# A change to a kernel

A Trainium2 kernel in raw Bass. Each change is traced through the code before it is run; then its result is given, and at the end why.

## The inputs

From the reference program:

~~~python
kernel_name = 'mk_rec_standalone_d1_rec_r8_24cf80'
~~~

The reference program's inputs, by name, type and shape:

~~~text
r_target_item: int32 [256, 2]
r_hist_item: int32 [256, 200, 2]
r_neg_hist_item: int32 [256, 200, 2]
r_hist_valid_lens: int32 [256]
r_sparse_feature: int32 [256, 8]
L0_rec_dense_feature: float32 [256, 16]
L0_rec_emb: float32 [12500, 32]
L0_rec_gru_wih: float32 [192, 64]
L0_rec_gru_whh: float32 [192, 64]
L0_rec_gru_bih: float32 [192]
L0_rec_gru_bhh: float32 [192]
L0_rec_augru_wih: float32 [192, 64]
L0_rec_augru_whh: float32 [192, 64]
L0_rec_augru_bih: float32 [192]
L0_rec_augru_bhh: float32 [192]
L0_rec_att_w1: float32 [256, 64]
L0_rec_att_b1: float32 [64]
L0_rec_att_w2: float32 [64, 16]
L0_rec_att_b2: float32 [16]
L0_rec_att_w3: float32 [16, 1]
L0_rec_att_b3: float32 [1]
L0_rec_bn_gamma: float32 [336]
L0_rec_bn_beta: float32 [336]
L0_rec_dnn_w1: float32 [336, 256]
L0_rec_dnn_b1: float32 [256]
L0_rec_dnn_w2: float32 [256, 128]
L0_rec_dnn_b2: float32 [128]
L0_rec_out_w: float32 [128, 1]
L0_rec_out_b: float32 [1]
~~~

## The kernel

This version passes the check below. Parts that the changes do not touch are left out, as marked.

~~~python
from contextlib import ExitStack
import concourse.bass as bass
from concourse import mybir
F32 = mybir.dt.float32
BF16 = mybir.dt.bfloat16
I32 = mybir.dt.int32
U32 = mybir.dt.uint32
ALU = mybir.AluOpType
ACT = mybir.ActivationFunctionType
AX = mybir.AxisListType
B, T, E, V = 256, 200, 32, 12500
D = 2 * E
HALF = D
P = 128
NSP = 8
ND = 16
HID1, HID2 = 256, 128
ATT1, ATT2 = 64, 16
BN_EPS = 1e-5
MASKED = 1e9
UN = 8
BODIES = T // UN
SLOTS = 2 * T + UN
MISC = 2 + NSP + 1
IDX = 2 * T
R_, Z_, N_ = 0, 1, 2
GRU, AUG = 0, 1
def build_dien(nc, lens_row, lens_col, ints, dense, emb, gate_w, gate_b, att_w1, att_b1, att_w2, att_b2,
               att_w3, att_b3, bn_par, w1, b1, w2, b2, out_w, out_b, out):
    ctx = ExitStack()
    with ctx:
        def sb(name, shape, dt=F32):
            return ctx.enter_context(nc.sbuf_tensor(name, shape, dt))
        def bank(name):
            return ctx.enter_context(nc.psum_tensor(name, [P, 512], F32))
        def sem(name):
            return ctx.enter_context(nc.semaphore(name))
        slot_x = sb("slot_x", [P, SLOTS, D])
        hist_a = sb("hist_a", [P, UN + 1 + T + 2, D])
        fetched = sb("fetched", [P, UN, D])
        slot_idx = sb("slot_idx", [P, 2 * T, 2], U32)
        stage_idx = sb("stage_idx", [P, UN, 2], U32)
        misc_idx = sb("misc_idx", [P, 2, 2 + NSP], U32)
        spare = [(UN + 1 + 3) * D]
        def early(shape, dt=F32, rows_=P):
            n = 1
            for k in shape:
                n *= k
            words = n if dt != BF16 else n // 2
            flat = hist_a[:, :, :].rearrange("p k d -> p (k d)")[0:rows_, spare[0]:spare[0] + words]
            spare[0] += words
            assert spare[0] <= (UN + 1 + T) * D
            flat = flat if dt == F32 else flat.bitcast(dt)
            return flat if len(shape) == 1 else flat.rearrange("p (a b) -> p a b", a=shape[0])
# ... lines 55 to 67 left out
        iota_p = sb("iota_p", [P, 1])
# ... lines 69 to 72 left out
        ends = sb("ends", [P, 2])
        ends_i = sb("ends_i", [1, 2], I32)
        ends_f = sb("ends_f", [1, 2])
        gate_open = sb("gate_open", [P, 1])
        table_call = sb("table_call", [P, 1])
        ident = sb("ident", [P, P])
        ones_b = sb("ones_b", [P, P], BF16)
        gw = sb("gw", [P, 12, P])
        minus_r = sb("minus_r", [P, P])
# ... lines 82 to 105 left out
        att_bc = sb("att_bc", [P, 2 * UN, 2 * D])
        r_t = sb("r_t", [P, 2 * D])
        z_t = sb("z_t", [P, 2 * D])
        az_t = sb("az_t", [P, 2 * D])
        m_t = sb("m_t", [P, 2 * D])
        n_t = sb("n_t", [P, 2 * D])
        v_t = sb("v_t", [P, 2 * D])
        keep_t = sb("keep_t", [P, 2 * D])
        state = sb("state", [P, 2, 2 * D])
# ... lines 115 to 135 left out
        bank_r = [bank(f"bank_r{q}") for q in range(2)]
        bank_z = [bank(f"bank_z{q}") for q in range(2)]
        bank_n = [bank(f"bank_n{q}") for q in range(2)]
# ... lines 139 to 141 left out
        att_dram = nc.dram_tensor("att_dram", [2, 2, 2 * T + UN, D], F32, kind="Internal").ap()
# ... lines 143 to 153 left out
        s_stage = sem("s_stage")
        s_pair = [sem(f"s_pair{p}") for p in range(4)]
        s_target = sem("s_target")
        s_sparse = sem("s_sparse")
        s_turned = sem("s_turned")
        s_filed = sem("s_filed")
# ... lines 160 to 166 left out
        s_zero_b = sem("s_zero_b")
# ... lines 168 to 181 left out
        s_pd = [sem(f"s_pd{c}") for c in range(2)]
        s_bc = sem("s_bc")
        s_bc_both = sem("s_bc_both")
        s_stored = sem("s_stored")
        s_spt = sem("s_spt")
        s_feat = sem("s_feat")
        s_dt = sem("s_dt")
# ... lines 189 to 212 left out
                self.keep_ok = sem(f"{name}_keep_ok")
                self.v_ok = sem(f"{name}_v_ok")
        alone = Steps("alone")
        beside = Steps("beside")
        both = Steps("both")
        def cols(tile, pair, off=0, u=0):
            if not pair:
                return tile[:, off + u % 2 * D:off + (u % 2 + 1) * D]
            four = tile[:, off:off + 4 * D].rearrange("p (k d) -> p k d", d=D)
            return four[:, 0:4:3, :] if u % 2 == 0 else four[:, 1:3, :]
        def own(tile, pair):
            return tile[:, :].rearrange("p (c d) -> p c d", d=D) if pair else tile[:, 0:D]
        def blocks(tile, first, n):
            flat = tile[:, :, :].rearrange("p k d -> p (k d)")
            return flat[:, bass.ds(limited(first * D, 0, flat.shape[1] - n * D), n * D)]
        def b_slot(top, u):
            return top - 1 - u
        def pair_of_states(c, base, u):
            return blocks(hist_a, base + (UN + 1 + u), 2) if c == 0 else blocks(slot_x, b_slot(base, u + 1), 2)
        def pair_of_inputs(c, base, u):
            return blocks(slot_x, base + u, 2) if c == 0 else blocks(slot_x, b_slot(base, u + 1), 2)
        def bounds(eng):
            eng.wait_ge(s_bounds, 1)
            slots = eng.value_load(ends_i[0:1, 0:1], min_val=T + UN, max_val=2 * T)
            steps = eng.value_load(ends_i[0:1, 1:2], min_val=1, max_val=T)
            n_slots = eng.snap((slots + (UN - 1)) >> 3)
            n_b = eng.snap((steps + (UN - 1)) >> 3)
            return n_slots, n_b
        def limited(value, low, high):
            return value if isinstance(value, int) else value.with_bounds(min_val=low, max_val=high)
        block = ctx.enter_context(nc.Block())
        @block.sync
        def _(sp):
# ... lines 246 to 271 left out
            def save_att(c):
                flat = att_dram[c, :, 0:T, :]
                sp.wait_ge(s_ptc[c], 1)
                n = 0
                for k in range(4):
                    row, left = k * P, min(P, 2 * T - k * P)
                    while left:
                        s, t0 = row // T, row % T
                        m = min(left, T - t0)
                        at = row - k * P
                        sp.dma_start(flat[s, t0:t0 + m, :], prob_t[at:at + m, k, :]).then_inc(s_pd[c], 16)
                        row, left, n = row + m, left - m, n + 1
                sp.wait_ge(s_pd[c], 16 * n)
            def load_att(c, first, at, landed):
                for s in range(2):
                    src = att_dram[c, s, bass.ds(first, UN), :].rearrange("(a t) d -> a t d", a=1)
                    sp.dma_start(att_bc[s * D:(s + 1) * D, bass.ds(at, UN), c * D:(c + 1) * D],
                                 src.to_broadcast([D, UN, D])).then_inc(landed, 16)
# ... lines 290 to 293 left out
            with sp.Fori(0, n_b) as i:
                first = held(sp, "first", (i + 1) * UN, UN, T + UN)
                at = held(sp, "at", ((i + 1) & 1) * UN, 0, UN)
                sp.wait_ge(beside.az_ok, i * UN + 1)
                sp.wait_ge(s_bc, i * 32 + 32)
                load_att(0, first, at, s_bc)
            save_att(1)
            first = held(sp, "first_a", n_b * UN, UN, T)
            sp.wait_ge(beside.az_ok, n_b * UN)
            sp.wait_ge(s_bc, n_b * 32 + 32)
            load_att(0, first, 0, s_bc_both)
            load_att(1, 0, 0, s_bc_both)
# ... lines 306 to 318 left out
        def _(pool):
# ... lines 320 to 333 left out
            def gather(dst, idx):
                return nc.gpsimd.indirect_dma_start(
                    out=dst, out_offset=None, in_=emb[:, :],
                    in_offset=bass.IndirectOffsetOnAxis(ap=idx, axis=0))
            flat_idx = slot_idx[:, :, :].rearrange("p k f -> p (k f)")
            def fetch_half(i, k, first):
                if not first:
                    pool.wait_ge(s_pair[2 * k], i * 64)
                    pool.wait_ge(s_pair[2 * k + 1], i * 64)
                nc.gpsimd.tensor_copy(stage_idx[:, :, :].rearrange("p k f -> p (k f)")[:, k * UN:(k + 1) * UN],
                                      flat_idx[:, bass.ds(i * (2 * UN) + k * UN, UN)]).then_inc(s_stage, 1)
                pool.wait_ge(s_stage, i * 2 + (k + 1))
                if not first:
                    pool.wait_ge(s_turned, i * 2 + (k - 1))
                nc.gpsimd.tensor_tensor(gate_open[:, :], iota_p[:, :], iota_p[:, :], ALU.add)
                for q in range(4):
                    for f in range(2):
                        slot = 4 * k + q
                        gather(fetched[:, slot, f * E:(f + 1) * E],
                               stage_idx[:, slot, f:f + 1]).then_inc(s_pair[slot // 2], 16)
            pool.wait_ge(s_table, 1)
            fetch_half(0, 0, True)
            fetch_half(0, 1, True)
            for c in range(2):
                for f in range(2):
                    gather(target[:, c, f * E:(f + 1) * E], misc_idx[:, c, f:f + 1]).then_inc(s_target, 16)
            n_slots, n_b = bounds(pool)
            with pool.Fori(1, n_slots) as i:
                i = pool.snap(limited(i, 1, 2 * BODIES - 1))
                fetch_half(i, 0, False)
                fetch_half(i, 1, False)
            with pool.Fori(0, n_b) as i:
                base = pool.snap(i * UN)
                top = pool.snap(limited(n_slots * UN - base, UN, 2 * T))
                for u in range(UN):
                    pool.wait_ge(beside.state_ok, base + (u + 2))
                    nc.gpsimd.tensor_copy(blocks(slot_x, b_slot(top, u), 1),
                                          state[:, (u + 1) % 2, D:2 * D]).then_inc(s_stored, 1)
            for c in range(2):
                for f in range(NSP):
                    gather(sparse[:, c, f * E:(f + 1) * E], misc_idx[:, c, 2 + f:3 + f]).then_inc(s_sparse, 16)
        @block.tensor
        def _(pe):
# ... lines 377 to 396 left out
            def turn(m, k, q):
                pe.wait_ge(s_pair[2 * k + q], m * 64 + 64)
                if q == 0 and not (isinstance(m, int) and m == 0):
                    pe.wait_ge(s_filed, m * 8 + (4 * k - 3))
                pair = fetched[:, 4 * k + 2 * q:4 * k + 2 * q + 2, :].rearrange("p k d -> p (k d)")
                done = nc.tensor.transpose(turn_bank[k][:, P * q:P * (q + 1)], pair, ident[:, :])
                if q == 1:
                    done.then_inc(s_turned, 1)
            def seed(to, off, c, bias, w, x):
                at = off + c * P
                mm(to[:, at:at + P], bias_w[:, bias, :], ones_b[:, :], start=at == 0, stop=w is None,
                   skip_group_check=True)
                if w is not None:
                    mm(to[:, at:at + P], gw[:, w, :], x, start=False, stop=True, skip_group_check=True)
            def seed_rz(q, kind, c, x):
                seed(bank_r[q], 0, c, 4 * kind + R_, 6 * kind + R_, x)
                seed(bank_z[q], 0, c, 4 * kind + Z_, 6 * kind + Z_, x)
            def seed_n(q, kind, c, x):
                seed(bank_n[q], 0, c, 4 * kind + 2, 6 * kind + N_, x)
                seed(bank_n[q], 4 * D, c, 4 * kind + 3, None, None)
            def add_state(to, off, c, u, w, h):
                if c is None:
                    dst = cols(to, True, off, u)
                else:
                    at = off + c * P + (u % 2 if c == 0 else 1 - u % 2) * D
                    dst = to[:, at:at + D]
                return mm(dst, w, h, start=False, stop=True, skip_group_check=True)
            def att_layer1(c, base, p, n1):
                pe.wait_ge(s_qh[c], n1)
                pe.wait_ge(s_a1[c], n1)
                to = bank_1[:, 0:P]
                mm(to, aw1[:, 1, :], pair_of_states(c, base, 2 * p), start=True, stop=False)
                mm(to, aw1[:, 3, :], qh[:, p % 2, :, :], start=False, stop=True).then_inc(s_l1[c], 1)
            def att_layer2(c, p, n1, body1):
                pe.wait_ge(s_a1[c], n1 + 1)
                if p == 0:
                    pe.wait_ge(s_sc[c], body1)
                mm(bank_2[:, 0:P], aw2[:, p, :], att1[:, :], start=p == 0, stop=p == 3,
                   skip_group_check=True).then_inc(s_l2[c], 1)
            def att_layer3(c, body1):
                pe.wait_ge(s_a2[c], body1)
                mm(bank_2[:, P:P + 8], att2[:, :], aw3[:, :], start=True, stop=True,
                   skip_group_check=True).then_inc(s_l3[c], 1)
            def att_extras(c, base, i, u):
                if u % 2 == 0:
                    att_layer1(c, base, u // 2, i * 4 + (u // 2 + 1))
                else:
                    att_layer2(c, u // 2, i * 4 + (u // 2 + 1), i + 1)
                if u == UN - 1:
                    att_layer3(c, i + 1)
# ... lines 447 to 466 left out
            def phase1(i, turning):
                base = pe.snap(i * UN) if not isinstance(i, int) else i * UN
                for u in range(UN):
                    q, t1 = u // 2 % 2, base + (u + 1)
                    pe.wait_ge(alone.state_ok, t1)
                    h = blocks(hist_a, base + (UN + u), 1)
                    add_state(bank_r[0], 0, 0, u, gw[:, 3 + R_, :], h).then_inc(alone.r_mm, 1)
                    add_state(bank_n[q], 4 * D, 0, u, gw[:, 3 + N_, :], h).then_inc(alone.n_mm, 1)
                    add_state(bank_z[0], 0, 0, u, gw[:, 3 + Z_, :], h).then_inc(alone.z_mm, 1)
                    if turning and u % 2:
                        turn(i + 1, u // 4, u // 2 % 2)
                    att_extras(0, base - UN, i, u)
# ... lines 479 to 500 left out
            def att_turn(c):
                pe.wait_ge(s_prob[c], 1)
                flat = prob[:, :, :].rearrange("p s t -> p (s t)")
                for k in range(4):
                    n = min(P, 2 * T - k * P)
                    last = nc.tensor.transpose(bank_2[0:n, k * D:(k + 1) * D], flat[:, k * P:k * P + n],
                                               ident[0:D, 0:D])
                last.then_inc(s_pt[c], 1)
# ... lines 509 to 511 left out
               skip_group_check=True).then_inc(s_l3[1], 1)
            pe.wait_ge(alone.state_ok, T + 1)
            pe.wait_ge(s_filed, n_slots * 8 + 1)
            def seed_chain(q, kind, c, x):
                seed_rz(q, kind, c, x)
                seed_n(q, kind, c, x)
            first_top = limited(n_slots * UN, T + UN, 2 * T)
            seed_chain(0, AUG, 0, pair_of_states(0, 0, 0))
            seed_chain(0, GRU, 1, pair_of_inputs(1, first_top, 0))
            pe.wait_ge(s_zero_b, 1)
            with pe.Fori(0, n_b) as i:
                base = pe.snap(i * UN)
                top = pe.snap(limited(n_slots * UN - base, UN, 2 * T))
                for u in range(UN):
                    q = u // 2 % 2
                    pe.wait_ge(beside.state_ok, base + (u + 1))
                    for to, off, g, done in ((bank_r, 0, R_, beside.r_mm), (bank_n, 4 * D, N_, beside.n_mm),
                                             (bank_z, 0, Z_, beside.z_mm)):
                        add_state(to[q], off, 0, u, gw[:, 6 + 3 + g, :], state[:, u % 2, 0:D])
                        add_state(to[q], off, 1, u, gw[:, 3 + g, :], state[:, u % 2, D:2 * D]).then_inc(done, 1)
                    if u % 2 == 0:
                        seed_chain(1 - q, AUG, 0, pair_of_states(0, base, u + 2))
                    else:
                        seed_chain(1 - q, GRU, 1, pair_of_inputs(1, top, u + 1))
                    if u == 0:
                        pe.wait_ge(s_stored, base + 2)
                    att_extras(1, top + UN, i, u)
            top = pe.snap(limited(n_slots * UN - n_b * UN, 0, 2 * T))
            pe.wait_ge(s_stored, n_b * UN + 2)
            for u in range(UN):
                att_extras(1, top + UN, n_b, u)
            done = pe.snap(limited(n_b * UN, UN, T))
            first = pe.snap(sp_min(pe, "first_pair", done, T - UN))
            pe.wait_ge(beside.n_ok, n_b * UN)
            seed_chain(0, AUG, 0, pair_of_states(0, first, 0))
            seed_chain(0, AUG, 1, pair_of_inputs(1, first_top, 0))
            att_turn(1)
            n_rest = pe.snap(sp_max(pe, BODIES - n_b, n_b))
            with pe.Fori(0, n_rest) as i:
# ... lines 551 to 553 left out
                for u in range(UN):
                    q, t1 = u // 2 % 2, begun + (u + 1)
                    pe.wait_ge(both.keep_ok, t1)
                    add_state(bank_r[q], 0, None, u, minus_r[:, :], keep_t[:, :])
                    pe.wait_ge(both.v_ok, t1)
                    add_state(bank_r[q], 0, None, u, gw[:, 9 + R_, :], v_t[:, :]).then_inc(both.r_mm, 1)
                    pe.wait_ge(both.state_ok, t1)
                    h = state[:, u % 2, :]
                    add_state(bank_n[q], 4 * D, None, u, gw[:, 9 + N_, :], h).then_inc(both.n_mm, 1)
                    add_state(bank_z[q], 0, None, u, gw[:, 9 + Z_, :], h).then_inc(both.z_mm, 1)
                    if u % 2 == 0:
                        seed_chain(1 - q, AUG, 0, pair_of_states(0, base, u + 2))
                    else:
                        seed_chain(1 - q, AUG, 1, pair_of_inputs(1, top, u + 1))
            pe.wait_ge(s_sparse, 16 * 2 * NSP)
            pe.wait_ge(s_ptc[1], 1)
            for c in range(2):
# ... lines 571 to 593 left out
        def _(act):
            A = nc.scalar.activation
            def file_piece(m, k, n):
                e, s = n // 2, n % 2
                if n == 0:
                    act.wait_ge(s_turned, m * 2 + (k + 1))
                src = turn_bank[k][e * D:(e + 1) * D, 0:2 * P].rearrange("p (q c) -> p q c", q=2)[:, :, s * D:(s + 1) * D]
                dst = slot_x[s * D:(s + 1) * D, bass.ds(m * UN + (4 * k + e), 2, step=2), :]
                A(dst, src, ACT.Copy).then_inc(s_filed, 1)
            def sig_r(s, bank_, u, pair, t1):
                act.wait_ge(s.r_mm, t1)
                A(own(r_t, pair), cols(bank_, pair, 0, u), ACT.Sigmoid).then_inc(s.r_ok, 1)
            def sig_z(s, bank_, u, pair, t1):
                act.wait_ge(s.z_mm, t1)
                A(own(z_t, pair), cols(bank_, pair, 0, u), ACT.Sigmoid).then_inc(s.z_ok, 1)
            def tanh(s, bank_, u, pair, t1):
                act.wait_ge(s.pre_ok, t1)
                A(own(n_t, pair), cols(bank_, pair, 0, u), ACT.Tanh).then_inc(s.n_ok, 1)
            def att_relu1(c, i, p):
                n1 = i * 4 + (p + 1)
                act.wait_ge(s_l1q[c], n1)
                act.wait_ge(s_l2[c], n1)
                A(att1[:, :], bank_1[:, 0:P], ACT.Relu).then_inc(s_a1[c], 1)
            def att_relu2(c, i):
                act.wait_ge(s_l2[c], i * 4 + 5)
                A(att2[:, :], bank_2[:, 0:P], ACT.Relu, bias=ab2[:, :]).then_inc(s_a2[c], 1)
            def load_gate_functions():
                A(table_call[:, :], iota_p[:, :], ACT.Sigmoid)
# ... lines 622 to 666 left out
            def exps(c):
                act.wait_ge(s_max[c], 1)
                for s in range(2):
                    last = A(prob[:, s, :], score[c][:, s, 2 * UN:], ACT.Exp, bias=smx[:, s:s + 1],
                             accum_out=ssum[:, s:s + 1])
                last.then_inc(s_exp[c], 1)
                load_gate_functions()
            exps(0)
            with act.Fori(0, n_b) as i:
                base = act.snap(i * UN)
                for u in range(UN):
                    q, t1 = u // 2 % 2, base + (u + 1)
                    sig_r(beside, bank_r[q], u, True, t1)
                    if u % 2:
                        att_relu1(1, i, u // 2)
                    sig_z(beside, bank_z[q], u, True, t1)
                    tanh(beside, bank_n[q], u, True, t1)
                    if u == UN - 1:
                        att_relu2(1, i)
            for p in range(4):
# ... lines 687 to 705 left out
        def _(dve):
            v = nc.vector
            count = [0]
            def link(ins):
                count[0] += 1
                ins.then_inc(s_dve, 1)
                dve.wait_ge(s_dve, count[0])
# ... lines 713 to 756 left out
                                     from_b[:, 0:T, f], ALU.subtract))
                link(v.tensor_tensor(rows[:, f, 0:T], rows[:, f, 0:T], keep_a, ALU.mult))
                link(v.tensor_tensor(slot_idx[:, 0:T, f], rows[:, f, 0:T], from_b[:, 0:T, f], ALU.add))
            v.tensor_copy(slot_idx[:, T:, :].rearrange("p k f -> p (k f)"),
                          from_b[:, T:, :].rearrange("p k f -> p (k f)")).then_inc(s_table, 1)
            dve.wait_ge(s_weights, 128)
            v.memset(bias_w[:, :, :].rearrange("p g c -> p (g c)").bitcast(F32), 0.0)
# ... lines 764 to 790 left out
            v.memset(feat[2][0:D, :], 0.0)
            v.memset(mv[:, :, :], 0.0)
            v.memset(state[:, 0, :], 0.0)
            v.memset(att_bc[:, :, D:2 * D], 1.0)
            first_counts = [s_filed, s_stored, s_stored, alone.state_ok, beside.state_ok]
            for c in range(2):
                first_counts += [s_qh[c], s_a1[c], s_l2[c]]
            for k, free in enumerate(first_counts):
# ... lines 799 to 804 left out
            def sums(s, bank_, u, pair, t1):
                dve.wait_ge(s.r_ok, t1)
                dve.wait_ge(s.n_mm, t1)
                v.tensor_tensor(own(m_t, pair), cols(bank_, pair, 4 * D, u), own(r_t, pair),
                                ALU.mult).then_inc(s.mul_ok, 1)
                dve.wait_ge(s.mul_ok, t1)
                v.tensor_tensor(cols(bank_, pair, 0, u), own(m_t, pair), cols(bank_, pair, 0, u),
                                ALU.add).then_inc(s.pre_ok, 1)
            def kept(s, n, w, before, t1):
                return v.scalar_tensor_tensor(keep_t[:, 0:n], w[:, 0:n], -1.0, before, ALU.add,
                                              ALU.mult).then_inc(s.keep_ok, 1)
            def new_state(s, n, w, after, t1, lead):
                dve.wait_ge(s.n_ok, t1)
                v.tensor_tensor(v_t[:, 0:n], w[:, 0:n], n_t[:, 0:n], ALU.mult).then_inc(s.v_ok, 1)
                dve.wait_ge(s.v_ok, t1 + lead)
                dve.wait_ge(s.keep_ok, t1 + lead)
                v.tensor_tensor(after, v_t[:, 0:n], keep_t[:, 0:n], ALU.subtract).then_inc(s.state_ok, 1)
            def pair_step(s, u, flip, t1, lead):
                sums(s, bank_n[u // 2 % 2], u, True, t1)
                dve.wait_ge(s.z_ok, t1)
                a = blocks(att_bc, flip * (UN * 2) + 2 * u, 2)
                v.tensor_tensor(az_t[:, :], z_t[:, :], a, ALU.mult).then_inc(s.az_ok, 1)
                dve.wait_ge(s.az_ok, t1)
                kept(s, 2 * D, az_t, state[:, u % 2, :], t1)
                if s is beside:
                    dve.wait_ge(s_stored, t1)
                new_state(s, 2 * D, az_t, state[:, (u + 1) % 2, :], t1, lead)
            def att_query(c, base, p):
                twice = query[c][:, :].rearrange("p (o d) -> p o d", o=1).to_broadcast([P, 2, D])
                v.tensor_tensor(qh[:, p % 2, :, :], twice,
                                pair_of_states(c, base, 2 * p).rearrange("p (o d) -> p o d", o=2),
                                ALU.mult).then_inc(s_qh[c], 1)
            def file_scores(c, i):
                dve.wait_ge(s_l3[c], i + 1)
                src = bank_2[:, P:P + 8].rearrange("p (g s) -> p s g", s=2)
                for e in range(2):
                    at = e if c == 0 else 1 - e
                    to = limited(i * UN + at, 0, UN + T + at)
                    last = v.tensor_copy(score[c][:, :, bass.ds(to, 4, step=2)], src[e * D:(e + 1) * D])
                last.then_inc(s_sc[c], 1)
            def att_add_query(c, i, p):
                twice = hq[c][:, :].rearrange("p (o d) -> p o d", o=1).to_broadcast([P, 2, D])
                to = bank_1[:, 0:P].rearrange("p (o d) -> p o d", o=2)
                dve.wait_ge(s_l1[c], i * 4 + (p + 1))
                v.tensor_tensor(to, to, twice, ALU.add).then_inc(s_l1q[c], 1)
            def att_extras(c, base, i, u):
                back, here = base
                if u % 2 == 0:
                    att_add_query(c, i, u // 2)
                if u == 1:
                    file_scores(c, i)
                if u % 2 and u < UN - 1:
                    att_query(c, back, (u + 1) // 2)
                if u == UN - 1 and here is not None:
                    att_query(c, here, 0)
            def phase1(i):
                base = dve.snap(i * UN) if not isinstance(i, int) else i * UN
                for u in range(UN):
                    t1 = base + (u + 1)
                    sums(alone, bank_n[u // 2 % 2], u, False, t1)
                    dve.wait_ge(alone.z_ok, t1)
                    kept(alone, D, z_t, blocks(hist_a, base + (UN + u), 1), t1)
                    new_state(alone, D, z_t, blocks(hist_a, base + (UN + 1 + u), 1), t1, 0)
                    if u == UN - 1:
                        dve.wait_ge(alone.state_ok, base + 3)
                    att_extras(0, (base - UN, base), i, u)
# ... lines 871 to 899 left out
            with dve.Fori(0, n_b) as i:
                base = dve.snap(i * UN)
                top = dve.snap(limited(n_slots * UN - base, UN, 2 * T))
                flip = dve.snap(i & 1)
                dve.wait_ge(s_bc, i * 32 + 32)
                for u in range(UN):
                    pair_step(beside, u, flip, base + (u + 1), 0)
                    if u == UN - 1:
                        dve.wait_ge(s_stored, base + 4)
                    att_extras(1, (top + UN, top), i, u)
            top = dve.snap(limited(n_slots * UN - n_b * UN, 0, 2 * T))
            for u in range(UN):
                att_extras(1, (top + UN, None), n_b, u)
            file_scores(1, n_b + 1)
            dve.wait_ge(s_stored, n_b * UN + 2)
            dve.wait_ge(beside.state_ok, n_b * UN + 1)
            link(v.memset(state[:, 0, D:2 * D], 0.0))
            v.tensor_copy(v_t[:, :], state[:, 0, :]).then_inc(both.v_ok, 1)
            v.memset(keep_t[:, :], 0.0).then_inc(both.keep_ok, 1)
# ... lines 919 to 921 left out
            with dve.Fori(0, n_rest) as i:
                begun = dve.snap(i * UN)
                flip = dve.snap(i & 1)
                dve.wait_ge(s_bc_both, i * 64 + 64)
                for u in range(UN):
                    pair_step(both, u, flip, begun + (u + 1), 1)
            dve.wait_ge(s_spt, 1)
            dve.wait_ge(both.state_ok, n_rest * UN + 1)
            for c in range(2):
# ... lines 931 to 953 left out
def held(eng, name, value, low, high):
    out = eng.alloc_register(name)
    eng.reg_mov(out, eng.to_reg(value))
    return bass.RuntimeValue.of_register_unchecked(out, min_val=low, max_val=high)
def sp_max(eng, a, b):
    out = eng.alloc_register("larger")
    eng.reg_alu(out, eng.to_reg(a), eng.to_reg(b), ALU.max)
    return bass.RuntimeValue.of_register_unchecked(out, min_val=BODIES // 2, max_val=BODIES)
def sp_min(eng, name, a, b):
    out = eng.alloc_register(name)
    eng.reg_alu(out, eng.to_reg(a), b, ALU.min)
    return bass.RuntimeValue.of_register_unchecked(out, min_val=0, max_val=b)
def _twice(w):
    import numpy as np
    n, m = w.shape
    o = np.zeros((2 * n, 2 * m), w.dtype)
    o[:n, :m] = w
    o[n:, m:] = w
    return o
def kernel(**inputs):
# ... lines 974 to 1024 left out
    aps = [nc.dram_tensor(k, a.shape, mybir.dt.from_np(a.dtype), kind="ExternalInput").ap()
           for k, a in arrays.items()]
    out = nc.dram_tensor("out", (1, B), F32, kind="ExternalOutput").ap()
# ... lines 1028 to 1031 left out
~~~

## The check

Each version is built for the chip and then run in the instruction-level simulator with its race detector on. The run must end, and the outputs must be finite and agree with the reference within bounds. A version can fail by a data race, a semaphore race, a deadlock, NaN or inf, wrong values, a read of memory that it has not written, or a refusal by the build. The simulator fills memory that was never written with NaN and refuses most reads of bytes that still belong to an earlier tile. The race detector takes semaphore waits and drains, with what follows from them, as order. Queue order serves between TensorE's matmuls and transposes, except in the row-tile case below; on another engine it does not order a compute instruction's write after an earlier compute instruction's read, whatever the distance. It also counts as data races, when nothing orders them, two engines on one PSUM bank and 32-partition quadrant, reads included; two matmuls from different row tiles of one tiling mode into one bank and quadrant; and two Pool instructions in which different Q7 cores both read or both write the same 16 partitions, the cores being counted from each operand's start partition. A wait on an engine's compute instruction covers its earlier compute instructions. Most reads of SBUF or PSUM bytes last written under another tensor's name are refused, padding included.

## Change 1, to the kernel above

~~~diff
--- before.py
+++ after.py
@@ -38,7 +38,7 @@
         slot_x = sb("slot_x", [P, SLOTS, D])
         hist_a = sb("hist_a", [P, UN + 1 + T + 2, D])
         fetched = sb("fetched", [P, UN, D])
-        slot_idx = sb("slot_idx", [P, 2 * T, 2], U32)
+        slot_idx = sb("slot_idx", [P, 2 * T + 2, 2], U32)
         stage_idx = sb("stage_idx", [P, UN, 2], U32)
         misc_idx = sb("misc_idx", [P, 2, 2 + NSP], U32)
         spare = [(UN + 1 + 3) * D]
@@ -73,8 +73,8 @@
         ends = sb("ends", [P, 2])
         ends_i = sb("ends_i", [1, 2], I32)
         ends_f = sb("ends_f", [1, 2])
-        gate_open = sb("gate_open", [P, 1])
         table_call = sb("table_call", [P, 1])
+        past_stage = sb("past_stage", [P, 1])
         ident = sb("ident", [P, P])
         ones_b = sb("ones_b", [P, P], BF16)
         gw = sb("gw", [P, 12, P])
@@ -182,7 +182,6 @@
         s_pd = [sem(f"s_pd{c}") for c in range(2)]
         s_bc = sem("s_bc")
         s_bc_both = sem("s_bc_both")
-        s_stored = sem("s_stored")
         s_spt = sem("s_spt")
         s_feat = sem("s_feat")
         s_dt = sem("s_dt")
@@ -213,13 +212,17 @@
                 self.keep_ok = sem(f"{name}_keep_ok")
                 self.v_ok = sem(f"{name}_v_ok")
         alone = Steps("alone")
-        beside = Steps("beside")
+        aug_a = Steps("aug_a")
+        gru_b = Steps("gru_b")
         both = Steps("both")
         def cols(tile, pair, off=0, u=0):
             if not pair:
                 return tile[:, off + u % 2 * D:off + (u % 2 + 1) * D]
             four = tile[:, off:off + 4 * D].rearrange("p (k d) -> p k d", d=D)
             return four[:, 0:4:3, :] if u % 2 == 0 else four[:, 1:3, :]
+        def chain_cols(c, off, u):
+            at = off + (u % 2 if c == 0 else 1 - u % 2) * D
+            return slice(at, at + D)
         def own(tile, pair):
             return tile[:, :].rearrange("p (c d) -> p c d", d=D) if pair else tile[:, 0:D]
         def blocks(tile, first, n):
@@ -294,12 +297,12 @@
             with sp.Fori(0, n_b) as i:
                 first = held(sp, "first", (i + 1) * UN, UN, T + UN)
                 at = held(sp, "at", ((i + 1) & 1) * UN, 0, UN)
-                sp.wait_ge(beside.az_ok, i * UN + 1)
+                sp.wait_ge(aug_a.az_ok, i * UN + 1)
                 sp.wait_ge(s_bc, i * 32 + 32)
                 load_att(0, first, at, s_bc)
             save_att(1)
             first = held(sp, "first_a", n_b * UN, UN, T)
-            sp.wait_ge(beside.az_ok, n_b * UN)
+            sp.wait_ge(aug_a.az_ok, n_b * UN)
             sp.wait_ge(s_bc, n_b * 32 + 32)
             load_att(0, first, 0, s_bc_both)
             load_att(1, 0, 0, s_bc_both)
@@ -336,39 +339,36 @@
                     out=dst, out_offset=None, in_=emb[:, :],
                     in_offset=bass.IndirectOffsetOnAxis(ap=idx, axis=0))
             flat_idx = slot_idx[:, :, :].rearrange("p k f -> p (k f)")
-            def fetch_half(i, k, first):
+            staged = stage_idx[:, :, :].rearrange("p k f -> p (k f)")
+            def stage(i, p):
+                nc.gpsimd.tensor_copy(staged[:, 4 * p:4 * p + 4],
+                                      flat_idx[:, bass.ds(i * (2 * UN) + 4 * p, 4)]).then_inc(s_stage, 1)
+            def fetch_pair(i, p, first):
+                nxt, j = (p + 1) % 4, i + (p + 1) // 4
                 if not first:
-                    pool.wait_ge(s_pair[2 * k], i * 64)
-                    pool.wait_ge(s_pair[2 * k + 1], i * 64)
-                nc.gpsimd.tensor_copy(stage_idx[:, :, :].rearrange("p k f -> p (k f)")[:, k * UN:(k + 1) * UN],
-                                      flat_idx[:, bass.ds(i * (2 * UN) + k * UN, UN)]).then_inc(s_stage, 1)
-                pool.wait_ge(s_stage, i * 2 + (k + 1))
-                if not first:
-                    pool.wait_ge(s_turned, i * 2 + (k - 1))
-                nc.gpsimd.tensor_tensor(gate_open[:, :], iota_p[:, :], iota_p[:, :], ALU.add)
-                for q in range(4):
+                    pool.wait_ge(s_turned, i * 4 + (p - 3))
+                if not first or p == 3:
+                    pool.wait_ge(s_pair[nxt], j * 64)
+                pool.wait_ge(s_stage, i * 4 + (p + 1))
+                stage(j, nxt)
+                for slot in (2 * p, 2 * p + 1):
                     for f in range(2):
-                        slot = 4 * k + q
                         gather(fetched[:, slot, f * E:(f + 1) * E],
-                               stage_idx[:, slot, f:f + 1]).then_inc(s_pair[slot // 2], 16)
+                               stage_idx[:, slot, f:f + 1]).then_inc(s_pair[p], 16)
             pool.wait_ge(s_table, 1)
-            fetch_half(0, 0, True)
-            fetch_half(0, 1, True)
+            stage(0, 0)
+            for p in range(4):
+                fetch_pair(0, p, True)
             for c in range(2):
                 for f in range(2):
                     gather(target[:, c, f * E:(f + 1) * E], misc_idx[:, c, f:f + 1]).then_inc(s_target, 16)
             n_slots, n_b = bounds(pool)
             with pool.Fori(1, n_slots) as i:
                 i = pool.snap(limited(i, 1, 2 * BODIES - 1))
-                fetch_half(i, 0, False)
-                fetch_half(i, 1, False)
-            with pool.Fori(0, n_b) as i:
-                base = pool.snap(i * UN)
-                top = pool.snap(limited(n_slots * UN - base, UN, 2 * T))
-                for u in range(UN):
-                    pool.wait_ge(beside.state_ok, base + (u + 2))
-                    nc.gpsimd.tensor_copy(blocks(slot_x, b_slot(top, u), 1),
-                                          state[:, (u + 1) % 2, D:2 * D]).then_inc(s_stored, 1)
+                for p in range(4):
+                    fetch_pair(i, p, False)
+            pool.wait_ge(s_stage, n_slots * 4 + 1)
+            nc.gpsimd.tensor_tensor(past_stage[:, :], iota_p[:, :], iota_p[:, :], ALU.add)
             for c in range(2):
                 for f in range(NSP):
                     gather(sparse[:, c, f * E:(f + 1) * E], misc_idx[:, c, 2 + f:3 + f]).then_inc(s_sparse, 16)
@@ -400,26 +400,22 @@
                     pe.wait_ge(s_filed, m * 8 + (4 * k - 3))
                 pair = fetched[:, 4 * k + 2 * q:4 * k + 2 * q + 2, :].rearrange("p k d -> p (k d)")
                 done = nc.tensor.transpose(turn_bank[k][:, P * q:P * (q + 1)], pair, ident[:, :])
-                if q == 1:
-                    done.then_inc(s_turned, 1)
-            def seed(to, off, c, bias, w, x):
-                at = off + c * P
+                done.then_inc(s_turned, 1)
+            def seed(to, at, bias, w, x):
                 mm(to[:, at:at + P], bias_w[:, bias, :], ones_b[:, :], start=at == 0, stop=w is None,
                    skip_group_check=True)
                 if w is not None:
                     mm(to[:, at:at + P], gw[:, w, :], x, start=False, stop=True, skip_group_check=True)
-            def seed_rz(q, kind, c, x):
-                seed(bank_r[q], 0, c, 4 * kind + R_, 6 * kind + R_, x)
-                seed(bank_z[q], 0, c, 4 * kind + Z_, 6 * kind + Z_, x)
-            def seed_n(q, kind, c, x):
-                seed(bank_n[q], 0, c, 4 * kind + 2, 6 * kind + N_, x)
-                seed(bank_n[q], 4 * D, c, 4 * kind + 3, None, None)
-            def add_state(to, off, c, u, w, h):
-                if c is None:
-                    dst = cols(to, True, off, u)
-                else:
-                    at = off + c * P + (u % 2 if c == 0 else 1 - u % 2) * D
-                    dst = to[:, at:at + D]
+            def seed_rz(q, kind, at, x):
+                seed(bank_r[q], at, 4 * kind + R_, 6 * kind + R_, x)
+                seed(bank_z[q], at, 4 * kind + Z_, 6 * kind + Z_, x)
+            def seed_n(q, kind, at, x):
+                seed(bank_n[q], at, 4 * kind + 2, 6 * kind + N_, x)
+                seed(bank_n[q], 4 * D + at, 4 * kind + 3, None, None)
+            def seed_all(q, kind, at, x):
+                seed_rz(q, kind, at, x)
+                seed_n(q, kind, at, x)
+            def add_state(dst, w, h):
                 return mm(dst, w, h, start=False, stop=True, skip_group_check=True)
             def att_layer1(c, base, p, n1):
                 pe.wait_ge(s_qh[c], n1)
@@ -470,9 +466,9 @@
                     q, t1 = u // 2 % 2, base + (u + 1)
                     pe.wait_ge(alone.state_ok, t1)
                     h = blocks(hist_a, base + (UN + u), 1)
-                    add_state(bank_r[0], 0, 0, u, gw[:, 3 + R_, :], h).then_inc(alone.r_mm, 1)
-                    add_state(bank_n[q], 4 * D, 0, u, gw[:, 3 + N_, :], h).then_inc(alone.n_mm, 1)
-                    add_state(bank_z[0], 0, 0, u, gw[:, 3 + Z_, :], h).then_inc(alone.z_mm, 1)
+                    add_state(cols(bank_r[0], False, 0, u), gw[:, 3 + R_, :], h).then_inc(alone.r_mm, 1)
+                    add_state(cols(bank_n[q], False, 4 * D, u), gw[:, 3 + N_, :], h).then_inc(alone.n_mm, 1)
+                    add_state(cols(bank_z[0], False, 0, u), gw[:, 3 + Z_, :], h).then_inc(alone.z_mm, 1)
                     if turning and u % 2:
                         turn(i + 1, u // 4, u // 2 % 2)
                     att_extras(0, base - UN, i, u)
@@ -512,39 +508,47 @@
                skip_group_check=True).then_inc(s_l3[1], 1)
             pe.wait_ge(alone.state_ok, T + 1)
             pe.wait_ge(s_filed, n_slots * 8 + 1)
-            def seed_chain(q, kind, c, x):
-                seed_rz(q, kind, c, x)
-                seed_n(q, kind, c, x)
             first_top = limited(n_slots * UN, T + UN, 2 * T)
-            seed_chain(0, AUG, 0, pair_of_states(0, 0, 0))
-            seed_chain(0, GRU, 1, pair_of_inputs(1, first_top, 0))
-            pe.wait_ge(s_zero_b, 1)
-            with pe.Fori(0, n_b) as i:
+            seed_all(0, AUG, 0, pair_of_states(0, 0, 0))
+            seed_all(1, GRU, 0, pair_of_inputs(1, first_top, 0))
+            def chain_step(s, c, kind, u, t1, h):
+                pe.wait_ge(s.state_ok, t1)
+                for to, off, g, done in ((bank_r, 0, R_, s.r_mm), (bank_n, 4 * D, N_, s.n_mm), (bank_z, 0, Z_, s.z_mm)):
+                    add_state(to[c][:, chain_cols(c, off, u)], gw[:, 6 * kind + 3 + g, :], h).then_inc(done, 1)
+            def chain_seed(s, c, kind, t1, x):
+                pe.wait_ge(s.r_ok, t1)
+                pe.wait_ge(s.z_ok, t1)
+                seed_rz(c, kind, 0, x)
+                pe.wait_ge(s.n_ok, t1)
+                seed_n(c, kind, 0, x)
+            def phase2(i, first):
                 base = pe.snap(i * UN)
                 top = pe.snap(limited(n_slots * UN - base, UN, 2 * T))
                 for u in range(UN):
-                    q = u // 2 % 2
-                    pe.wait_ge(beside.state_ok, base + (u + 1))
-                    for to, off, g, done in ((bank_r, 0, R_, beside.r_mm), (bank_n, 4 * D, N_, beside.n_mm),
-                                             (bank_z, 0, Z_, beside.z_mm)):
-                        add_state(to[q], off, 0, u, gw[:, 6 + 3 + g, :], state[:, u % 2, 0:D])
-                        add_state(to[q], off, 1, u, gw[:, 3 + g, :], state[:, u % 2, D:2 * D]).then_inc(done, 1)
-                    if u % 2 == 0:
-                        seed_chain(1 - q, AUG, 0, pair_of_states(0, base, u + 2))
+                    chain_step(aug_a, 0, AUG, u, base + (u + 1), state[:, u % 2, 0:D])
+                    if u % 2 == 0 and not (first and u == 0):
+                        chain_seed(gru_b, 1, GRU, base + u, pair_of_inputs(1, top, u))
+                    if u % 2:
+                        att_layer2(1, u // 2, i * 4 + (u // 2 + 1), i + 1)
+                    if u == UN - 1:
+                        att_layer3(1, i + 1)
+                    chain_step(gru_b, 1, GRU, u, base + (u + 1), blocks(slot_x, b_slot(top, u - 1), 1))
+                    if u % 2:
+                        chain_seed(aug_a, 0, AUG, base + (u + 1), pair_of_states(0, base, u + 1))
                     else:
-                        seed_chain(1 - q, GRU, 1, pair_of_inputs(1, top, u + 1))
-                    if u == 0:
-                        pe.wait_ge(s_stored, base + 2)
-                    att_extras(1, top + UN, i, u)
+                        att_layer1(1, top + UN, u // 2, i * 4 + (u // 2 + 1))
+            pe.wait_ge(s_zero_b, 1)
+            phase2(0, True)
+            with pe.Fori(1, n_b) as i:
+                phase2(pe.snap(limited(i, 1, BODIES - 1)), False)
             top = pe.snap(limited(n_slots * UN - n_b * UN, 0, 2 * T))
-            pe.wait_ge(s_stored, n_b * UN + 2)
+            pe.wait_ge(gru_b.state_ok, n_b * UN + 1)
             for u in range(UN):
                 att_extras(1, top + UN, n_b, u)
             done = pe.snap(limited(n_b * UN, UN, T))
             first = pe.snap(sp_min(pe, "first_pair", done, T - UN))
-            pe.wait_ge(beside.n_ok, n_b * UN)
-            seed_chain(0, AUG, 0, pair_of_states(0, first, 0))
-            seed_chain(0, AUG, 1, pair_of_inputs(1, first_top, 0))
+            seed_all(0, AUG, 0, pair_of_states(0, first, 0))
+            seed_all(0, AUG, P, pair_of_inputs(1, first_top, 0))
             att_turn(1)
             n_rest = pe.snap(sp_max(pe, BODIES - n_b, n_b))
             with pe.Fori(0, n_rest) as i:
@@ -554,17 +558,17 @@
                 for u in range(UN):
                     q, t1 = u // 2 % 2, begun + (u + 1)
                     pe.wait_ge(both.keep_ok, t1)
-                    add_state(bank_r[q], 0, None, u, minus_r[:, :], keep_t[:, :])
+                    add_state(cols(bank_r[q], True, 0, u), minus_r[:, :], keep_t[:, :])
                     pe.wait_ge(both.v_ok, t1)
-                    add_state(bank_r[q], 0, None, u, gw[:, 9 + R_, :], v_t[:, :]).then_inc(both.r_mm, 1)
+                    add_state(cols(bank_r[q], True, 0, u), gw[:, 9 + R_, :], v_t[:, :]).then_inc(both.r_mm, 1)
                     pe.wait_ge(both.state_ok, t1)
                     h = state[:, u % 2, :]
-                    add_state(bank_n[q], 4 * D, None, u, gw[:, 9 + N_, :], h).then_inc(both.n_mm, 1)
-                    add_state(bank_z[q], 0, None, u, gw[:, 9 + Z_, :], h).then_inc(both.z_mm, 1)
+                    add_state(cols(bank_n[q], True, 4 * D, u), gw[:, 9 + N_, :], h).then_inc(both.n_mm, 1)
+                    add_state(cols(bank_z[q], True, 0, u), gw[:, 9 + Z_, :], h).then_inc(both.z_mm, 1)
                     if u % 2 == 0:
-                        seed_chain(1 - q, AUG, 0, pair_of_states(0, base, u + 2))
+                        seed_all(1 - q, AUG, 0, pair_of_states(0, base, u + 2))
                     else:
-                        seed_chain(1 - q, AUG, 1, pair_of_inputs(1, top, u + 1))
+                        seed_all(1 - q, AUG, P, pair_of_inputs(1, top, u + 1))
             pe.wait_ge(s_sparse, 16 * 2 * NSP)
             pe.wait_ge(s_ptc[1], 1)
             for c in range(2):
@@ -596,7 +600,7 @@
             def file_piece(m, k, n):
                 e, s = n // 2, n % 2
                 if n == 0:
-                    act.wait_ge(s_turned, m * 2 + (k + 1))
+                    act.wait_ge(s_turned, m * 4 + (2 * k + 2))
                 src = turn_bank[k][e * D:(e + 1) * D, 0:2 * P].rearrange("p (q c) -> p q c", q=2)[:, :, s * D:(s + 1) * D]
                 dst = slot_x[s * D:(s + 1) * D, bass.ds(m * UN + (4 * k + e), 2, step=2), :]
                 A(dst, src, ACT.Copy).then_inc(s_filed, 1)
@@ -675,12 +679,17 @@
             with act.Fori(0, n_b) as i:
                 base = act.snap(i * UN)
                 for u in range(UN):
-                    q, t1 = u // 2 % 2, base + (u + 1)
-                    sig_r(beside, bank_r[q], u, True, t1)
-                    if u % 2:
-                        att_relu1(1, i, u // 2)
-                    sig_z(beside, bank_z[q], u, True, t1)
-                    tanh(beside, bank_n[q], u, True, t1)
+                    for c, s in ((0, aug_a), (1, gru_b)):
+                        mine, t1 = slice(c * D, (c + 1) * D), base + (u + 1)
+                        at = chain_cols(c, 0, u)
+                        act.wait_ge(s.r_mm, t1)
+                        A(r_t[:, mine], bank_r[c][:, at], ACT.Sigmoid).then_inc(s.r_ok, 1)
+                        act.wait_ge(s.z_mm, t1)
+                        A(z_t[:, mine], bank_z[c][:, at], ACT.Sigmoid).then_inc(s.z_ok, 1)
+                        act.wait_ge(s.pre_ok, t1)
+                        A(n_t[:, mine], bank_n[c][:, at], ACT.Tanh).then_inc(s.n_ok, 1)
+                        if c == 0 and u % 2:
+                            att_relu1(1, i, u // 2)
                     if u == UN - 1:
                         att_relu2(1, i)
             for p in range(4):
@@ -757,7 +766,8 @@
                                      from_b[:, 0:T, f], ALU.subtract))
                 link(v.tensor_tensor(rows[:, f, 0:T], rows[:, f, 0:T], keep_a, ALU.mult))
                 link(v.tensor_tensor(slot_idx[:, 0:T, f], rows[:, f, 0:T], from_b[:, 0:T, f], ALU.add))
-            v.tensor_copy(slot_idx[:, T:, :].rearrange("p k f -> p (k f)"),
+            v.memset(slot_idx[:, 2 * T:, :], 0)
+            v.tensor_copy(slot_idx[:, T:2 * T, :].rearrange("p k f -> p (k f)"),
                           from_b[:, T:, :].rearrange("p k f -> p (k f)")).then_inc(s_table, 1)
             dve.wait_ge(s_weights, 128)
             v.memset(bias_w[:, :, :].rearrange("p g c -> p (g c)").bitcast(F32), 0.0)
@@ -791,8 +801,7 @@
             v.memset(feat[2][0:D, :], 0.0)
             v.memset(mv[:, :, :], 0.0)
             v.memset(state[:, 0, :], 0.0)
-            v.memset(att_bc[:, :, D:2 * D], 1.0)
-            first_counts = [s_filed, s_stored, s_stored, alone.state_ok, beside.state_ok]
+            first_counts = [s_filed, alone.state_ok, aug_a.state_ok, gru_b.state_ok]
             for c in range(2):
                 first_counts += [s_qh[c], s_a1[c], s_l2[c]]
             for k, free in enumerate(first_counts):
@@ -819,16 +828,35 @@
                 dve.wait_ge(s.v_ok, t1 + lead)
                 dve.wait_ge(s.keep_ok, t1 + lead)
                 v.tensor_tensor(after, v_t[:, 0:n], keep_t[:, 0:n], ALU.subtract).then_inc(s.state_ok, 1)
-            def pair_step(s, u, flip, t1, lead):
-                sums(s, bank_n[u // 2 % 2], u, True, t1)
+            def both_step(u, flip, t1):
+                sums(both, bank_n[u // 2 % 2], u, True, t1)
+                dve.wait_ge(both.z_ok, t1)
+                a = blocks(att_bc, flip * (UN * 2) + 2 * u, 2)
+                v.tensor_tensor(az_t[:, :], z_t[:, :], a, ALU.mult).then_inc(both.az_ok, 1)
+                dve.wait_ge(both.az_ok, t1)
+                kept(both, 2 * D, az_t, state[:, u % 2, :], t1)
+                new_state(both, 2 * D, az_t, state[:, (u + 1) % 2, :], t1, 1)
+            def chain_step(s, c, w, before, after, u, t1, flip):
+                mine = slice(c * D, (c + 1) * D)
+                dve.wait_ge(s.r_ok, t1)
+                dve.wait_ge(s.n_mm, t1)
+                v.tensor_tensor(m_t[:, mine], bank_n[c][:, chain_cols(c, 4 * D, u)], r_t[:, mine],
+                                ALU.mult).then_inc(s.mul_ok, 1)
+                dve.wait_ge(s.mul_ok, t1)
+                to = bank_n[c][:, chain_cols(c, 0, u)]
+                v.tensor_tensor(to, m_t[:, mine], to, ALU.add).then_inc(s.pre_ok, 1)
                 dve.wait_ge(s.z_ok, t1)
-                a = blocks(att_bc, flip * (UN * 2) + 2 * u, 2)
-                v.tensor_tensor(az_t[:, :], z_t[:, :], a, ALU.mult).then_inc(s.az_ok, 1)
-                dve.wait_ge(s.az_ok, t1)
-                kept(s, 2 * D, az_t, state[:, u % 2, :], t1)
-                if s is beside:
-                    dve.wait_ge(s_stored, t1)
-                new_state(s, 2 * D, az_t, state[:, (u + 1) % 2, :], t1, lead)
+                if c == 0:
+                    v.tensor_tensor(az_t[:, mine], z_t[:, mine], blocks(att_bc, flip * (UN * 2) + 2 * u, 1),
+                                    ALU.mult).then_inc(s.az_ok, 1)
+                    dve.wait_ge(s.az_ok, t1)
+                v.scalar_tensor_tensor(keep_t[:, mine], w[:, mine], -1.0, before, ALU.add,
+                                       ALU.mult).then_inc(s.keep_ok, 1)
+                dve.wait_ge(s.n_ok, t1)
+                v.tensor_tensor(v_t[:, mine], w[:, mine], n_t[:, mine], ALU.mult).then_inc(s.v_ok, 1)
+                dve.wait_ge(s.v_ok, t1)
+                dve.wait_ge(s.keep_ok, t1)
+                v.tensor_tensor(after, v_t[:, mine], keep_t[:, mine], ALU.subtract).then_inc(s.state_ok, 1)
             def att_query(c, base, p):
                 twice = query[c][:, :].rearrange("p (o d) -> p o d", o=1).to_broadcast([P, 2, D])
                 v.tensor_tensor(qh[:, p % 2, :, :], twice,
@@ -903,16 +931,17 @@
                 flip = dve.snap(i & 1)
                 dve.wait_ge(s_bc, i * 32 + 32)
                 for u in range(UN):
-                    pair_step(beside, u, flip, base + (u + 1), 0)
+                    chain_step(aug_a, 0, az_t, state[:, u % 2, 0:D], state[:, (u + 1) % 2, 0:D], u, base + (u + 1), flip)
+                    chain_step(gru_b, 1, z_t, blocks(slot_x, b_slot(top, u - 1), 1), blocks(slot_x, b_slot(top, u), 1),
+                               u, base + (u + 1), None)
                     if u == UN - 1:
-                        dve.wait_ge(s_stored, base + 4)
+                        dve.wait_ge(gru_b.state_ok, base + 3)
                     att_extras(1, (top + UN, top), i, u)
             top = dve.snap(limited(n_slots * UN - n_b * UN, 0, 2 * T))
             for u in range(UN):
                 att_extras(1, (top + UN, None), n_b, u)
             file_scores(1, n_b + 1)
-            dve.wait_ge(s_stored, n_b * UN + 2)
-            dve.wait_ge(beside.state_ok, n_b * UN + 1)
+            dve.wait_ge(aug_a.state_ok, n_b * UN + 1)
             link(v.memset(state[:, 0, D:2 * D], 0.0))
             v.tensor_copy(v_t[:, :], state[:, 0, :]).then_inc(both.v_ok, 1)
             v.memset(keep_t[:, :], 0.0).then_inc(both.keep_ok, 1)
@@ -924,7 +953,7 @@
                 flip = dve.snap(i & 1)
                 dve.wait_ge(s_bc_both, i * 64 + 64)
                 for u in range(UN):
-                    pair_step(both, u, flip, begun + (u + 1), 1)
+                    both_step(u, flip, begun + (u + 1))
             dve.wait_ge(s_spt, 1)
             dve.wait_ge(both.state_ok, n_rest * UN + 1)
             for c in range(2):
~~~

### Trace

1. The hunks in order.
- `slot_idx` grows from 2T to 2T+2 rows.
- `gate_open` goes; `past_stage` [P,1] comes.
- `s_stored` goes.
- `beside` becomes `aug_a` and `gru_b`; `chain_cols` is new.
- SP waits on `aug_a.az_ok` in place of `beside.az_ok`.
- Pool fetches per pair (`stage`, `fetch_pair`, semaphores `s_stage`, `s_pair`, `s_turned`); its copy loop into `slot_x` goes.
- PE: every transpose increments `s_turned`; `seed`, `seed_rz`, `seed_n` take a column; `add_state` takes a destination.
- PE phase 2 gives chain c its own `bank_r[c]`, `bank_z[c]`, `bank_n[c]`, with the attention matmuls between the chains.
- ACT: `file_piece` counts by 4; phase 2 runs chain 0, then chain 1.
- DVE: a memset of the new `slot_idx` rows; the memset of `att_bc` goes; `first_counts` changes; `both_step` and `chain_step` are new, and B's state goes straight into `slot_x`.

2. Pool staging bounds. The last call is `fetch_pair(i, 3)` with i = 49 at most, so `stage(50, 0)` reads words 800..803. `slot_idx` holds 402*2 = 804 words, and rows 400..401 are written by `v.memset(slot_idx[:, 2 * T:, :], 0)` before the copy that increments `s_table`. In bounds and written.

3. Pool counts. `stage(0,0)` makes `s_stage` 1, and `fetch_pair(0,0)` waits for 1, then stages pair 1. At i=0, p=3 the wait is `s_pair[0] >= 64`, the four gathers of round 0. At i=1, p=0, `s_turned >= 4+0-3 = 1` is the turn of pair 0 in round 0. Could a later round's gathers meet an earlier wait on `s_pair`? They are issued only behind the preceding call's `s_pair[nxt] >= j*64` and behind the turn, which itself waited for the full count. The increments stay apart.

4. Turning. `file_piece` waits for `m*4 + 2k + 2`, so both transposes of bank k are in. The PE's `s_filed >= m*8 + (4*k-3)` still covers the earlier reads of that bank. No conflict there.

5. Helper signatures. The left-out lines of PE's phase1 may call `seed_rz` and `seed_n`; the third argument becomes a column. Chain 0 would pass 0 either way, and the lines are not printed, so nothing is drawn from them.

6. Phase 2 columns. At u=0, `pair_of_inputs(1, top, 0)` gives slots top-2 and top-1, so step 0 lies in column block 1; `chain_cols(1, 0, 0)` is D..2D. Step 1 takes 0..D. Chain 0 takes block u%2 of its state pair. The seeds and reads agree.

7. Phase 2 banks. `chain_seed(aug_a, ...)` at odd u waits for `r_ok`, `z_ok`, then `n_ok` of step u, so ACT is through with the bank, and DVE's in-place add precedes the tanh. Matmuls of the next step wait for `state_ok`, which follows all three activations. The seed at column 0 has `start`, and the Trainium skill's PSUM page says that clears the written bits of the bank in the quadrants written, so the seed at 4*D without `start` overwrites. Sound.

8. B's state in `slot_x`. Step 0 reads slot `b_slot(top, -1)` = top, the zero slots. Is DVE ordered behind the zeroing? DVE first waits for `gru_b.r_ok` and `n_mm`, which follow PE's `pe.wait_ge(s_zero_b, 1)`. Step u overwrites slot top-1-u, whose input was read by a seed ahead of that step's matmuls. After the loop PE waits for `gru_b.state_ok` at `n_b*UN + 1`. The lost Pool copy needs no other wait.

9. `att_bc`. Phase 2 reads `blocks(att_bc, flip*16 + 2u, 1)`, the A half only, which `load_att(0, ...)` writes. `both_step` reads both halves, after `s_bc_both`; part of that loading is left out. Nothing printed reads the B half earlier.

10. Attention on PE in body 0, u=0. PE runs aug step 0, gru step 0, then `att_layer1` for p=0. DVE runs aug, gru, `att_add_query`, which increments `s_l1q[1]`. This trip completes on the printed waits.

11. Body 0, u=1. PE issues aug step 1, then, ahead of gru step 1:
`att_layer2(1, u // 2, i * 4 + (u // 2 + 1), i + 1)`.
Its first wait, `s_a1[1] >= 2`, is met by `att_relu1(1, 0, 0)`, which ACT runs after aug's tanh of step 1 and before gru's. Then, because p is 0, `pe.wait_ge(s_sc[c], body1)` asks `s_sc[1] >= 1`.

12. Who raises `s_sc[1]`? `file_scores` ends with `last.then_inc(s_sc[c], 1)`, and DVE calls it from `att_extras` at u == 1. In the new DVE loop that call stands after `chain_step(gru_b, 1, ...)` of u=1. That step begins with `dve.wait_ge(s.r_ok, 2)`. ACT gives `gru_b.r_ok` 2 only after `act.wait_ge(s.r_mm, 2)`, and PE gives `gru_b.r_mm` 2 in `chain_step(gru_b, 1, GRU, 1, ...)`, which follows the blocked `att_layer2` in PE's stream. The ring is closed: PE, DVE, ACT, PE.

13. Could an earlier increment break the ring? `first_counts` lists `s_qh`, `s_a1`, `s_l2` per chain, not `s_sc`. The count itself argues against a seed: body i wants i+1, and `file_scores(1, 0)` makes the first. That wait keeps layer 2 from writing `bank_2` while DVE still reads the scores there; with a seed it would not cover that read. The earlier code had `att_extras` after both chains' matmuls of u, so DVE and ACT could finish step 1 while PE waited.

14. A second ring of the same kind, at u=7: `att_layer3(1, i + 1)` waits for `s_a2[1] >= i+1`. `att_relu2(1, i)` gives it, and ACT runs that only after gru's sigmoid and tanh of u=7, whose matmuls PE issues after `att_layer3`. Each body would stop here even without step 12. By count, relu2 of body i is the (i+1)th increment, and layer 3 needs that body's `att2`, so no seed fits.

15. Remaining places. `past_stage` is written by Pool only and reads `iota_p`; operands are SBUF. DVE's `scalar_tensor_tensor` takes SBUF operands, and its PSUM operations have one PSUM input. `sparse` gathers now run earlier; the buffer's layout is left out.

16. Weighing. No race or bounds fault was found ahead of body 0 of phase 2. The ring of step 12 does not depend on timing: at body 0, u=1 the PE queue cannot pass the wait on `s_sc[1]`, and the only printed increment needs matmuls queued behind it. The forecast is a hang in the first body of phase 2, with the left-out initial increments the only doubt.

Verdict before the run: it deadlocks (chance of passing: 4 in 100).

### Result

The version deadlocked.

~~~text
DeadlockException: Deadlock detected!
simulate(): machine quiescent with 12 timeline(s) still parked — deadlock:
  Core 0: ACT waits for PE, PE waits for DVE, DVE waits for ACT.
  The program has branches, so an instruction said to be still to come may never run.
  Core 0: ACT is stuck at I-2454 (Activation, kernel.py:686): gru_b_r_mm (Sem199) is 1 and must be >= 2. PE I-1115 (Matmult, kernel.py:419) would add 1, but comes 2 instructions after I-1105, where PE is stuck; 14 more instructions would add to it.
  Core 0: PE is stuck at I-1105 (Matmult, kernel.py:430): s_sc1 (Sem144) is 0 and must be >= 1. DVE I-3400 (TensorCopy, kernel.py:871) would add 1, but comes 12 instructions after I-3373, where DVE is stuck; 2 more instructions would add to it.
  Core 0: DVE is stuck at I-3373 (EventSemaphore, just before kernel.py:843): gru_b_r_ok (Sem202) is 1 and must be >= 2. ACT I-2433 (Activation, kernel.py:686) adds 1 on each pass of its loop, and ACT is stuck in that loop at I-2454; 7 more instructions would add to it.
  Core 0: SP is stuck at I-4112 (FusedRegOps, just before kernel.py:291): aug_a_az_ok 
~~~

## Trying a fix

Step 12 found it: ACT needs `gru_b_r_mm` 2, PE needs `s_sc1` 1, DVE needs `gru_b_r_ok` 2. The same slip stands in step 14, `att_layer3` against `s_a2[1]` at u=7. Both layers must follow that step's `gru_b` matmuls on PE.

~~~diff
--- before.py
+++ after.py
@@ -529,11 +529,10 @@
                     if u % 2 == 0 and not (first and u == 0):
                         chain_seed(gru_b, 1, GRU, base + u, pair_of_inputs(1, top, u))
-                    if u % 2:
-                        att_layer2(1, u // 2, i * 4 + (u // 2 + 1), i + 1)
-                    if u == UN - 1:
-                        att_layer3(1, i + 1)
                     chain_step(gru_b, 1, GRU, u, base + (u + 1), blocks(slot_x, b_slot(top, u - 1), 1))
                     if u % 2:
                         chain_seed(aug_a, 0, AUG, base + (u + 1), pair_of_states(0, base, u + 1))
+                        att_layer2(1, u // 2, i * 4 + (u // 2 + 1), i + 1)
+                        if u == UN - 1:
+                            att_layer3(1, i + 1)
                     else:
                         att_layer1(1, top + UN, u // 2, i * 4 + (u // 2 + 1))
~~~

With the `gru_b` matmuls of u issued first, DVE can finish step 1 and raise `s_sc[1]`, and ACT can finish step 7 and reach `att_relu2`. The seed placed ahead needs only `aug_a` counts already reachable. All counts stay the same, and the two chains stay separate. The remaining risk is a fault later than body 0, such as the earlier `sparse` gathers, whose buffer layout is left out, or wrong values from the zero slot. Chance of passing: 77 in 100.

The patched version passed the check.

The run confirms that the reordered waits can all be met and that no further fault shows; it was not run on a chip. The patch cures the fault. "Both layers must follow" is too strong: DVE could file the scores, and ACT run `att_relu2`, ahead of the `gru_b` step instead. Given up: layers 2 and 3 between the `aug_a` and `gru_b` matmuls of one u. `att_layer3` now holds back the next body's `aug_a` matmuls.

## Why change 1 failed

The rule is in the code: a wait cannot be met by work queued behind it on the same engine, even when the increment reaches it by way of two other engines. In the original kernel `att_extras` stood after both chains' matmuls, so DVE and ACT could finish the step while PE waited.

A chip should hang as well (not run): the waits form the cycle by themselves, and the Trainium skill's TensorE page says that only LDWEIGHTS are pulled ahead while matmuls keep program order.

The trace in hindsight. Step 12 decided it, and it holds. The bounds 800..803 in 804 words, the 64 on `s_pair` and the `s_a1` target of 2 recount as written. The failing run settles the doubt that step 16 left about a left-out initial increment: `s_sc1` is 0. Step 14's second ring at `att_layer3` stands by the code, but the failing run stopped before reaching it, and the patched version moved both layers at once, so no run shows that ring alone. Step 5 rested on left-out lines of phase1 and drew nothing from them.

To carry over. When a merged step is split into chains and side work is placed between them, take each wait in that side work and check that its increment on the other engines does not need the matmuls now queued behind it.
